# A change to a kernel

A Trainium2 kernel in raw Bass. Each change is traced through the code before it is run; then its result is given, and at the end why.

## The inputs

From the reference program:

~~~python
kernel_name = 'mk_gnn_ffn_d2_gnn_r16_0528b3'
~~~

The reference program's inputs, by name, type and shape:

~~~text
x: float32 [3125, 256]
src: int32 [50000]
dst: int32 [50000]
edge_type_16: int32 [50000]
edge_weight1: float32 [50000, 1]
L0_gnn_weight: float32 [16, 256, 256]
L0_ffn_gate_w: float32 [256, 16]
L0_ffn_gate_b: float32 [16]
L0_ffn_w1: float32 [16, 256, 512]
L0_ffn_w2: float32 [16, 256, 512]
L0_ffn_w3: float32 [16, 512, 256]
L1_gnn_W1: float32 [256, 256]
L1_gnn_a_src1: float32 [8, 32]
L1_gnn_a_dst1: float32 [8, 32]
L1_gnn_b1: float32 [256]
L1_gnn_W2: float32 [256, 256]
L1_gnn_a_src2: float32 [8, 32]
L1_gnn_a_dst2: float32 [8, 32]
L1_gnn_b2: float32 [256]
L1_ffn_sW1: float32 [256, 256]
L1_ffn_sb1: float32 [256]
L1_ffn_sW2: float32 [256, 128]
L1_ffn_sb2: float32 [128]
L1_ffn_sW3: float32 [128, 256]
L1_ffn_sb3: float32 [256]
L1_ffn_eW1: float32 [4, 256, 128]
L1_ffn_eb1: float32 [4, 128]
L1_ffn_eW2: float32 [4, 128, 64]
L1_ffn_eb2: float32 [4, 64]
L1_ffn_eW3: float32 [4, 64, 256]
L1_ffn_eb3: float32 [4, 256]
L1_ffn_gW: float32 [256, 4]
L1_ffn_gb: float32 [4]
~~~

## The kernel

This version passes the check below. Parts that the changes do not touch are left out, as marked.

~~~python
from contextlib import ExitStack
from itertools import islice
import concourse.bass as bass
from concourse import mybir
F32 = mybir.dt.float32
BF16 = mybir.dt.bfloat16
F32R = mybir.dt.float32r
I32 = mybir.dt.int32
U32 = mybir.dt.uint32
ALU = mybir.AluOpType
ACT = mybir.ActivationFunctionType
AX = mybir.AxisListType.X
P = 128
N = 3125
NT = 25
NP = NT * P
E = 50000
EW = 2 * P
ET = 196
S = 224
NS = NT + 1
SU = ET + NT
D = 256
R = 16
BIG = 1.0e30
CH = 8
CC = 2 * CH
NG4 = 4
NCH = S // CH
HW = 33
MSG = 8 * HW
ROW = MSG + 8
HID = 512
MT = (2 * NP + R * (P - 1)) // P
GT = 5
NGR = NT // GT
NG = 8
LAG = 7
GS = 4
# ... lines 40 to 45 stand in the diff
    def __init__(self, sem):
        self.sem = sem
        self.n = 0
    def put(self, ins):
        ins.then_inc(self.sem, 1)
        self.n += 1
        return self.n
# ... lines 53 to 60 left out
def build(nc, a, out):
    with ExitStack() as ctx:
        def sb(name, shape, dt=F32):
            return ctx.enter_context(nc.sbuf_tensor(name, shape, dt))
        def sem(name):
            return ctx.enter_context(nc.semaphore(name))
        def sems(name, n):
            return [sem(f"{name}{i}") for i in range(n)]
        def dram(name, shape, dt=F32):
            return nc.dram_tensor(name, shape, dt, kind="Internal").ap()
        vec, act, ten, pool, sync = nc.vector, nc.scalar, nc.tensor, nc.gpsimd, nc.sync
        PS = ctx.enter_context(nc.psum_tensor("banks", [P, 8, 512], F32))
        B = [PS[:, i, :] for i in range(8)]
        XS = dram("xs", [1 + NP, D])
        YS = dram("ys", [2 * KTH + MT * P, D])
        TR = dram("tr", [NP * R, D])
        HT = [dram(f"ht{i}", [NP, ROW]) for i in range(2)]
        names = ("src", "dst", "rel", "nrm")
        SE = {k: dram("se_" + k, [ET, EW], F32 if k == "nrm" else I32) for k in names}
        RD = dram("rd", [S, EW])
        DLD = dram("dld", [S, EW], BF16)
# ... lines 82 to 85 left out
        XT = sb("XT", [P, 2, NP])
        ident = sb("ident", [P, P])
        iorow = sb("iorow", [P, P])
        iocol = sb("iocol", [P, 1])
        iorowb = sb("iorowb", [P, P], BF16)
        onec = sb("onec", [P, 1])
        epsc = sb("epsc", [P, 1])
        ioi = sb("ioi", [P, P], I32)
        ioc = sb("ioc", [P, 1], I32)
        ios = sb("ios", [P, 4], I32)
        idx1T = sb("idx1T", [P, 512], I32)
        srcT = sb("srcT", [P, 512], I32)
        nrmT = sb("nrmT", [P, 512])
# ... lines 99 to 109 stand in the diff
            pass
        with nc.sbuf_tensor("below", [P, PARTS2_AT], F32):
            with nc.sbuf_tensor("parts2", [P, PARTS2], F32R) as parts2:
                pass
        arena = sb("arena", [P, ARENA])
        top = [0]
        def take(n, dt=F32):
            v = arena[:, top[0]:top[0] + n]
            top[0] += n
            assert top[0] <= ARENA, top[0]
            return v if dt == F32 else v.bitcast(dt)
# ... lines 121 to 126 left out
        dv, ac, pl = Own(sem("own_dve")), Own(sem("own_act")), Own(sem("own_pool"))
# ... lines 128 to 133 left out
        k_io, k_id, k_ok = sem("k_io"), sem("k_id"), sem("k_ok")
# ... lines 135 to 163 left out
        def dve_norm(L, before, keep=None, after=None):
            for g in range(NGR + 1):
# ... lines 166 to 181 left out
                for i in range((g - 1) * GT, g * GT):
                    if keep is None and i > 3:
                        vec.wait_ge(tp_ok, L + i - 3)
                    dst = xn[:, i % 4, :] if keep is None else keep[:, i, :]
# ... lines 186 to 197 left out
        def pe_norm(L, keep=None, then=None):
# ... lines 199 to 211 left out
        def act_norm(L, then=None):
# ... lines 213 to 240 left out
        flagf = take(2)
# ... lines 242 to 246 left out
        RW, RL = 125, 400
        ahead = [take(RL, dt=I32)[0:RW] for _ in range(2)]
        worse = take(RL)[0:RW]
        top[0] = base1
# ... lines 251 to 255 left out
        tf = take(2)
        ti = take(2, dt=I32)
        df = take(2)
        d128 = take(2)
        drow = take(EW)
        diag = take(2 * P).rearrange("p (g c) -> p g c", g=2)
# ... lines 262 to 268 stand in the diff
        tabs = [(i1, idx1T), (sf, srcT), (rows["nrm"], nrmT), (dl, dlT), (ne[:, :, 1:EW + 1], laT)]
        d_w, d_tr = sems("d_w", 4), sems("d_tr", 2)
        wh_ok, wl_ok = sem("wh_ok"), sem("wl_ok")
# ... lines 272 to 278 stand in the diff
        tr_rows = TR.rearrange("(n r) d -> n (r d)", r=R)
        def sp_weights():
# ... lines 281 to 285 left out
            sync.dma_start(ahead[0], a["dst"].rearrange("(p j) -> p j", j=RL)).then_inc(d_ch, 16)
            sync.dma_start(ahead[1][0:RW - 1, :], a["dst"][1:E - RL + 1].rearrange("(p j) -> p j", j=RL)).then_inc(d_ch, 16)
            sync.dma_start(ahead[1][RW - 1:RW, 0:RL - 1], a["dst"][E - RL + 1:E].rearrange("(p j) -> p j", p=1)).then_inc(d_ch, 16)
            sync.dma_start(ahead[1][RW - 1:RW, RL - 1:RL], a["dst"][E - 1:E].rearrange("(p j) -> p j", p=1)).then_inc(d_ch, 16)
        def act_weights():
            for g in range(4):
                q = slice(4 * g, 4 * g + 4)
                act.wait_ge(d_w[g], 32)
                act.copy(whi[:, :, q, :], wraw[:, :, q, :]).then_inc(wh_ok, 1)
# ... lines 295 to 326 left out
        def pe_rows(i):
            c = i % NX
            ten.wait_ge(xl_ok, i + 1)
            for j in range(8):
# ... lines 331 to 343 left out
                for n, (x, k, w) in enumerate(terms):
                    mm = ten.matmul(B[b][:, :], x[c][:, k, :], w[:, k, 2 * j:2 * j + 2, :].rearrange("p r d -> p (r d)"),
# ... lines 346 to 370 left out
        top[0] = base_sort
        VB = 3136
# ... lines 373 to 384 stand in the diff
            eng.load([reg], flagi[0:1, 0:1])
            with eng.If_ne(reg, 0):
                eng.wait_ge(d_tr[0], 64)
                eng.wait_ge(d_tr[1], 64)
                body()
        def pool_sort():
            for k in names:
                pool.dma_start(raw[k], inputs[k].rearrange("(p j) -> p j", j=RL)).then_inc(s_in, 16)
            pool.iota(Vi, [[1, VB]], base=0, channel_multiplier=0).then_inc(s_io, 1)
            pool.wait_ge(s_pos, 5)
            pool.wait_ge(d_cp, 192)
            for j in range(RL):
                pool.indirect_dma_start(REC, bass.IndirectOffsetOnAxis(ap=pi[:, j:j + 1], axis=0), recv["dst"][:, j, :],
                                        None).then_inc(s_rec, 16)
            pool.wait_ge(s_rec, 16 * RL)
            pool.dma_start(recv["dst"].rearrange("p j k -> p (j k)"),
                           REC.rearrange("(p j) k -> p (j k)", j=RL)).then_inc(s_back, 16)
            pool.wait_ge(s_raw, 4)
# ... lines 403 to 409 stand in the diff
                ten.wait_ge(s_hi, RL) if t == 0 else ten.wait_ge(s_wd, t)
                ten.matmul(B[6][:, 0:448], ones0, H[:, c:c + 448], start=True, stop=True)
                ten.matmul(B[7][:, 0:448], upper0, H[:, c:c + 448], start=True, stop=True).then_inc(s_mm, 1)
            ten.wait_ge(s_raw, 4)
        def dve_sort():
            own = Own(sem("sort_own"))
            def step(ins):
                vec.wait_ge(own.sem, own.put(ins))
            vec.wait_ge(s_in, 64)
            vec.wait_ge(s_io, 1)
            step(vec.memset(H, 0.0))
            step(vec.memset(carry, 0.0))
            step(vec.tensor_copy(Kf, raw["dst"]))
            step(vec.tensor_copy(V, Vi))
            for j in range(RL):
                vec.scalar_tensor_tensor(H[0:RW], V[0:RW], Kf[:, j:j + 1], H[0:RW], ALU.is_equal, ALU.add).then_inc(s_hi, 1)
# ... lines 426 to 441 left out
            for n, k in enumerate(names):
                vec.tensor_copy(recv[k][:, :, n], raw[k]).then_inc(s_pos, 1)
            vec.wait_ge(s_pos, 5)
            vec.wait_ge(s_back, 16)
            for n, k in enumerate(names):
                vec.tensor_copy(raw[k], recv[k][:, :, n]).then_inc(s_raw, 1)
        def pe_tables(i):
            if i == 2:
                ten.wait_ge(k_ok, WORSE)
                ten.matmul(B[7][0:1, 0:1], flagf[0:RW, 0:1], ones0[0:RW, 0:1], start=True, stop=True).then_inc(e_pe, 1)
            elif i == 3:
                unsorted(ten, pe_sort)
            elif i == 4:
                ten.wait_ge(k_ok, DIAG)
                for g in range(2):
                    ten.matmul(B[6][:, g * P:(g + 1) * P], ones0, diag[:, g, :], start=True, stop=True).then_inc(e_pe, 1)
# ... lines 458 to 463 stand in the diff
                    b = 6 + n % 2
                    if n == 0:
                        ten.wait_ge(q_ok, 9)
                    if n > 1:
                        ten.wait_ge(tb_ok, n - 1)
                    for g in range(4):
                        mm = ten.transpose(B[b][:, g * P:(g + 1) * P], src[:, g // 2, g % 2 * P:(g % 2 + 1) * P], ident[:, :])
                    mm.then_inc(e_pe, 1)
        def dve_tables(i):
            def step(ins):
                vec.wait_ge(dv.sem, dv.put(ins))
            if i == 2:
                vec.wait_ge(e_pe, 1)
                vec.tensor_copy(flagi[0:1, :], B[7][0:1, 0:1]).then_inc(k_ok, 1)
# ... lines 478 to 483 stand in the diff
                vec.wait_ge(d_rw, 32)
                step(vec.tensor_copy(ff, fi))
                step(vec.scalar_tensor_tensor(ff, sio, float(P), ff, ALU.mult, ALU.add))
                for g in range(2):
                    vec.tensor_scalar(diag[:, g, :], ident[:, :], ff[:, g:g + 1], None, ALU.mult).then_inc(k_ok, 1)
            elif i == 4:
                vec.wait_ge(e_pe, 3)
# ... lines 491 to 496 stand in the diff
                vec.tensor_scalar(df, df, float(NT), None, ALU.min).then_inc(k_ok, 1)
                vec.wait_ge(k_ok, SHIFT)
                dv.put(vec.tensor_scalar(d128, df, float(P), None, ALU.mult))
            elif i == 5:
                vec.wait_ge(e_pe, 5)
# ... lines 502 to 514 stand in the diff
                vec.tensor_copy(dlb, dl).then_inc(q_ok, 1)
                vec.tensor_tensor(ne[:, :, 1:EW], dl[:, :, 1:EW], dl[:, :, 0:EW - 1], ALU.not_equal).then_inc(q_ok, 1)
                vec.wait_ge(q_ok, 8)
                vec.tensor_scalar(rr, ne[:, :, 0:EW], -BIG, None, ALU.mult).then_inc(q_ok, 1)
            elif i == 7:
                for n, (src, dst) in enumerate(tabs):
                    vec.wait_ge(e_pe, 6 + n)
                    vec.tensor_copy(dst[:, :].rearrange("p (g s a) -> p g a s", g=2, a=2),
                                    B[6 + n % 2].rearrange("p (g a s) -> p g a s", g=2, a=2)).then_inc(tb_ok, 1)
        def pool_tables():
            unsorted(pool, pool_sort)
            pool.wait_ge(d_cp, 192)
# ... lines 527 to 534 stand in the diff
                                            bass.IndirectOffsetOnAxis(ap=ti[0:m, g:g + 1], axis=0)).then_inc(d_rw, 16)
        def sp_tables(i):
            if i == 7:
                sync.wait_ge(q_ok, 9)
                for src, dst in ((rr, RD), (dlb, DLD)):
                    sync.dma_start(dst[0:P, :], src[:, 0, :]).then_inc(d_dl, 16)
                    sync.dma_start(dst[P:S, :], src[0:S - P, 1, :]).then_inc(d_dl, 16)
# ... lines 542 to 556 left out
                dve_tables(i)
        def bank(eng, name):
# ... lines 559 to 607 stand in the diff
                    n = s % NG
                    if s >= NG:
                        vec.wait_ge(gm_ok, (s - NG) // GS + 1)
                    for h in range(2):
                        q = 2 * s + h
                        vec.tensor_scalar(OHr[:, n, h, :], iorow[:, :], dlT[:, q:q + 1], nrmT[:, q:q + 1], ALU.is_equal,
                                          ALU.mult).then_inc(oh_r, 1)
                if s >= LAG:
                    q = s - LAG
                    if q % CH == 0:
                        xo.load(q)
                    if q:
                        vec.wait_ge(ga_ok, q)
                    o = xf[:, bass.ds(xo.at(q), D)]
# ... lines 622 to 628 stand in the diff
        top[0] = LATER
        wx2 = [take(2 * 272).rearrange("p (k c) -> p k c", k=2) for _ in range(2)]
        bb2 = [take(D) for _ in range(2)]
        tad = take((NS + CH) * 8)
        raw_at = top[0]
# ... lines 634 to 649 left out
        top[0] = base0
# ... lines 651 to 668 left out
        both, sums, first = ([take(n * R) for n in (HALF, NT - HALF)] for _ in range(3))
# ... lines 670 to 687 left out
        top[0] = max(top[0], ix_at + NT * P + NT * 2 * MT)
# ... lines 689 to 705 left out
        def step(ins):
            vec.wait_ge(dv.sem, dv.put(ins))
# ... lines 708 to 726 left out
        def dve_route(b, t0, t1):
# ... lines 728 to 733 left out
            io = rows_of(iorow[:, 0:R], n)
# ... lines 735 to 829 left out
        def pe_routing():
            def logits(i):
# ... lines 832 to 835 left out
                for k in range(2):
                    mm = ten.matmul(B[b][:, n * R:(n + 1) * R], XT[:, k, i * P:(i + 1) * P], gw[:, k, :], start=(k == 0),
# ... lines 838 to 842 left out
            for b in range(2):
                mm = ten.matmul(B[4][:, 0:R], ones, last(b).rearrange("p r o -> p (r o)"), start=(b == 0), stop=(b == 1))
# ... lines 845 to 847 left out
            for k in range(2):
                ten.wait_ge(ix_ok, 2 * k + 2)
                for i in range(NT):
                    mm = ten.matmul(B[0][:, 0:2 * MT], ohp[:, k, i, :], ohj[:, k, i, :], start=(k == 0 and i == 0),
# ... lines 852 to 953 left out
        def pe_up(j):
# ... lines 955 to 957 left out
            for bank, W, done, used in ((c, W1, u1_ok, si_ok), (2 + c, W2, u2_ok, hd_ok)):
                if j > 1:
                    ten.wait_ge(used, j - 1)
                for h in range(4):
                    for k in range(2):
                        mm = ten.matmul(B[bank][:, h * P:(h + 1) * P], W[b][:, k, h * P:(h + 1) * P], xTt[c][:, k, :],
                                        start=(k == 0), stop=(k == 1))
                mm.then_inc(done, 1)
        def pe_down(j):
# ... lines 967 to 972 left out
            for n, (x, w, h) in enumerate(terms):
                mm = ten.matmul(B[4 + c][:, 0:D], x[c][:, h * P:(h + 1) * P], w[c][:, h, :], start=(n == 0), stop=(n == 11))
# ... lines 975 to 1030 left out
        def dve_combine(g):
            vec.wait_ge(d_cb[g % 2], 32 * (g // 2 + 1))
            for i in range(g * GT, g * GT + GT):
                y = YB[g % 2][:, :, i % GT, :]
                step(vec.scalar_tensor_tensor(X[:, i, :], y[:, 0], m8[:, i, 0:1], X[:, i, :], ALU.mult, ALU.add))
                vec.scalar_tensor_tensor(X[:, i, :], y[:, 1], m8[:, i, 1:2], X[:, i, :], ALU.mult, ALU.add).then_inc(cb_ok, 1)
# ... lines 1037 to 1043 stand in the diff
        acc3 = ACC.rearrange("p (n c) -> p n c", c=HW)
        NW_ = NS + CH
# ... lines 1046 to 1050 left out
        ft = take(NW_ * 8)
        TB = take(NW_ * 24, dt=BF16)
# ... lines 1053 to 1064 stand in the diff
        assert top[0] <= LATER, (top[0], LATER)
        O = [Gall[:, i * 5 * D:(i + 1) * 5 * D].rearrange("p (t c) -> p t c", c=D) for i in range(3)]
        O2 = [Gall[:, (3 + i) * 5 * D:(4 + i) * 5 * D].rearrange("p (t c) -> p t c", c=D) for i in range(3)]
        LOW = NT * R + NT * 8
        mo_ = Offsets(vec, rm, 8, (NS - 1) * 8)
# ... lines 1070 to 1085 stand in the diff
            return min(CH, SU - c * CH)
        def pe_project(L):
            def go(i):
# ... lines 1089 to 1093 left out
                for k in range(2):
                    mm = ten.matmul(B[b][:, 0:272], XT[:, k, i * P:(i + 1) * P], wx2[L][:, k, :], start=(k == 0), stop=(k == 1))
                mm.then_inc(pm_ok, 1)
            return go
        def act_project(L):
            def go(i):
# ... lines 1100 to 1103 left out
                if n:
                    act.wait_ge(d_ht[b], 16 * n)
                act.wait_ge(pm_ok, NT * L + i + 1)
                act.copy(hst[:, b, 0:MSG].rearrange("p (h c) -> p h c", c=HW)[:, :, 0:32],
                         B[b][:, 0:D].rearrange("p (h c) -> p h c", c=32)).then_inc(p2_ok, 1)
                act.copy(hst[:, b, MSG:ROW], B[b][:, D:D + 8]).then_inc(p2_ok, 1)
                act.copy(tad[:, i * 8:(i + 1) * 8], B[b][:, D + 8:D + 16]).then_inc(pj_ok, 1)
            return go
        def sp_project(L):
            for i in range(NT):
                sync.wait_ge(p2_ok, 2 * (NT * L + i + 1))
                sync.dma_start(HT[L][i * P:(i + 1) * P, :], hst[:, i % 4, :]).then_inc(d_ht[i % 4], 16)
# ... lines 1116 to 1130 stand in the diff
                if c > 1:
                    sync.wait_ge(scan_ok, k - 1)
                sync.dma_start(rep[b], RD[c * CH:(c + 1) * CH, :].rearrange("s (o c) -> s o c", o=1)
                               .to_broadcast([CH, 8, EW])).then_inc(d_rep[b], 16)
                if c > 1:
# ... lines 1136 to 1149 stand in the diff
                    act.wait_ge(oh_ok, k - 1)
                    act.wait_ge(mx_ok, k - 1)
                for j in range(CC):
                    q = c * CC + j
# ... lines 1154 to 1156 left out
            def widen(c):
                b, k = c % 2, L * NCH + c
                act.wait_ge(ob_ok, k + 1)
                if c > 1:
                    act.wait_ge(half_ok, turn(L, c - 2))
                act.copy(OH[b], OHb[b]).then_inc(oh_ok, 1)
            masks(0)
            for i in range(-2, NCH):
                n, q = i + 1, i + 2
                if 0 <= q < NCH:
                    scores(q)
                if 0 <= n < NCH:
                    if n:
                        act.wait_ge(f_in, L * (NCH - 1) + n)
                        act.activation(fc, fc, ACT.Exp).then_inc(f_ok, 1)
                    widen(n)
                    act.wait_ge(x_in, L * NCH + n + 1)
                    act.activation(EX[n % 2], EE, ACT.Exp).then_inc(x_ok, 1)
                if q + 1 < NCH and q >= 0:
                    masks(q + 1)
# ... lines 1177 to 1187 stand in the diff
                ten.wait_ge(sp_ok, k + 1)
                ten.wait_ge(ot_ok, k + 1)
                if c:
# ... lines 1191 to 1197 stand in the diff
                b, k = c % 2, L * NCH + c
                ten.wait_ge(scan_ok, k + 1)
                for n in range(2):
                    t = ten.transpose(B[7][:, EW + n * 8 * CH:EW + (n + 1) * 8 * CH], SC[:, n * P:(n + 1) * P],
                                      ident[0:8 * CH, 0:8 * CH])
# ... lines 1203 to 1207 left out
                for j in range(CC):
                    n = 25 * (j // 2)
                    mm = ten.matmul(B[6][:, n:n + 25], OHb[b][:, j, :], SB[:, j, 0:25], start=(j % 2 == 0), stop=(j % 2 == 1))
                mm.then_inc(mx_ok, 1)
            def products(c, j0, j1):
                b, k = c % 2, L * NCH + c
                for j in range(j0, min(j1, steps_of(c))):
                    n, t = j % 4, SU * L + c * CH + j
                    ten.wait_ge(w_ok, CH * k + j + 1)
                    if j == 0:
# ... lines 1218 to 1225 stand in the diff
                c, n, q = i, i + 1, i + 2
                c_on, n_on, q_on = (0 <= k < NCH for k in (c, n, q))
                if q_on:
                    last = scores(q)
                if n_on:
                    to_.load(n * CH)
# ... lines 1232 to 1235 left out
                last.then_inc(half_ok, 1)
                if q_on:
                    maxima(q)
                if n_on:
                    products(n, 0, 4).then_inc(pr_ok, 1)
        def thirds(place, src, rest, last, n):
            def put(go, ready):
                ins = go()
                ins.wait_op(dv.sem, ready, "sem-ge")
                return ins
# ... lines 1246 to 1257 left out
        def dve_gat(L):
# ... lines 1259 to 1324 left out
            def values(c):
# ... lines 1326 to 1341 left out
                state["max"] = after_own(vec.tensor_copy(Mo, M[:, bass.ds(mo_.at(c * CH), 8)]), state["max"])
                yield
                for j in range(CH):
                    if j == 0:
                        vec.wait_ge(vv_ok, k + 1)
                    o = M[:, bass.ds(mo_.at(c * CH + j), 8)]
                    state["max"] = after_own(vec.tensor_tensor(o, o, VV[:, j, :], ALU.max), state["max"])
                    yield
            def weights_of(c):
# ... lines 1351 to 1357 stand in the diff
                for t in (16, 32):
                    vec.wait_ge(dv.sem, v)
# ... lines 1360 to 1368 left out
                vec.tensor_tensor(e4, e4, pe[:, :, :, 40:48], ALU.subtract).then_inc(ee_ok, 1)
                yield
                vec.wait_ge(ee_ok, k + 1)
                vec.tensor_scalar(EE, EE, 0.0, None, ALU.min).then_inc(x_in, 1)
# ... lines 1373 to 1384 stand in the diff
                if c:
                    vec.wait_ge(f_ok, L * (NCH - 1) + c)
                    vec.wait_ge(ad_ok, SU * L + c * CH)
                    o = ACC[:, bass.ds(ao_.at(c * CH), MSG)].rearrange("p (h c) -> p h c", c=HW)
                    f = fc.rearrange("p (h o) -> p h o", o=1).to_broadcast([P, 8, HW])
                    state["rescaled"] = dv.put(vec.tensor_tensor(o, o, f, ALU.mult))
            state["max"] = dv.put(vec.memset(M, -BIG))
            first = dv.put(vec.memset(lo_, 0.0))
            for _ in thirds(lambda t: TB3[:, :, 16 * t:16 * t + 8], heads_of(tad), heads_of(ft), dv.sem, first):
# ... lines 1394 to 1468 left out
        top[0] = base0
# ... lines 1470 to 1478 left out
        top[0] = PARTS2_AT
# ... lines 1480 to 1486 left out
        rel = [nrmT, dlT, laT, srcT[:, :].bitcast(F32)]
# ... lines 1488 to 1490 left out
        at = raw_at
# ... lines 1492 to 1553 left out
        def pe_last_norm():
            def logits(i):
                terms = [(x, k, w) for x, w in ((xhi3, 0), (xhi3, 1), (xlo3, 0)) for k in range(2)]
                for n, (x, k, w) in enumerate(terms):
                    mm = ten.matmul(B[0][:, i * 4:(i + 1) * 4], x[:, k, i * P:(i + 1) * P], gWp[w][:, k, :], start=(n == 0),
                                    stop=(n == 5))
                mm.then_inc(lg_ok, 1)
            for i in range(NT):
# ... lines 1562 to 1564 left out
                src = xn[:, i % 4, :]
# ... lines 1566 to 1571 left out
        def dve_gates():
# ... lines 1573 to 1583 left out
            io = iorow[:, 0:8].rearrange("p (o r) -> p o r", o=1).to_broadcast([P, NT, 8])
# ... lines 1585 to 1611 left out
        def pe_unit(tc, n):
# ... lines 1613 to 1615 left out
            if n == ROWS:
                if tc == 0:
                    ten.wait_ge(wg_ok, 1)
                for i in range(nn // P):
                    mm = ten.transpose(unit_bank(m)[0:8, i * P:(i + 1) * P], wts[:, tc * 4 + i, :], ident[:, :])
# ... lines 1621 to 1624 left out
            if n in PAIR:
                q = n - PAIR[0]
                ten.wait_ge(v_ok, UNITS * tc + ROWS + 1)
                for w, end in ((wTh, 0), (wTl, 1)):
                    mm = ten.matmul(B[(7, 0)[q]][:, 0:nn], sel[0:8, q].rearrange("p h c -> p (h c)"), w[tc % 2][0:8, 0:nn],
# ... lines 1630 to 1633 left out
            for j, ((wh, wl), (xh, xl)) in enumerate(parts_):
                ten.matmul(unit_bank(m)[:, 0:nn], wh, xh, start=(j == 0), stop=False)
                ten.matmul(unit_bank(m)[:, 0:nn], wh, xl, start=False, stop=False)
                mm = ten.matmul(unit_bank(m)[:, 0:nn], wl, xh, start=False, stop=(j == 1))
# ... lines 1638 to 1679 left out
        def pe_outputs(tc):
            ten.wait_ge(l_ok, lows(tc, PAIR[1]))
            for q in range(width(tc) // P):
# ... lines 1683 to 1689 left out
                for n, ((xh, xl), (wh, wl)) in enumerate(pairs):
                    ten.matmul(o, xh, wh, start=(n == 0), stop=False)
                    ten.matmul(o, xh, wl, start=False, stop=False)
                    mm = ten.matmul(o, xl, wh, start=False, stop=(n == 3))
# ... lines 1694 to 1864 left out
~~~

## The check

Each version is built for the chip and then run in the instruction-level simulator with its race detector on. The run must end, and the outputs must be finite and agree with the reference within bounds. A version can fail by a data race, a semaphore race, a deadlock, NaN or inf, wrong values, a read of memory that it has not written, or a refusal by the build. The simulator fills memory that was never written with NaN and refuses most reads of bytes that still belong to an earlier tile.

## Change 1, to the kernel above

~~~diff
--- before.py
+++ after.py
@@ -40,6 +40,9 @@
 NW = 3
 HALF = 15
 NX = 3
+RB = 40
+RG = 25
+GIVEN0 = (4 - RG) % 4
 KTH = 4096
 WHOLE = 12582912.0
 class Own:
@@ -99,11 +102,13 @@
         dlT = sb("dlT", [P, 512])
         laT = sb("laT", [P, 512])
         doff = {m: sb(f"doff{m}", [1, S], I32) for m in (8, 48, D, MSG)}
+        slot_r, slot_g, need = (sb(n, [1, S], I32) for n in ("slot_r", "slot_g", "need"))
+        given = sb("given", [1, 64], I32)
         bns = sb("bns", [P, 10, 6])
         mv = sb("mv", [P, NT, 2])
         rstd = sb("rstd", [P, NT])
         xn = sb("xn", [P, 4, D])
-        ARENA = 34344
+        ARENA = 34296
         PARTS = 2 * 2 * R * D + 2 * NX * 2 * P
         PARTS2_AT, PARTS2 = 12216, 16234
         with nc.sbuf_tensor("parts", [P, PARTS], F32R) as parts:
@@ -262,7 +267,10 @@
         junk = take(EW)
         def pair(n, dt=F32):
             return take(n, dt=dt).rearrange("p (g c) -> p g c", g=2)
-        rows = {k: pair(512, F32 if k == "nrm" else I32) for k in names}
+        by_step = ("dst", "nrm")
+        rows = {k: pair(512, F32 if k == "nrm" else I32) for k in by_step}
+        by_block = {k: pair(512, I32) for k in ("src", "rel")}
+        brow, bmod = take(S)[0:1], take(S)[0:1]
         i1, sf, dl = pair(512), pair(512), pair(512)
         dlb = pair(256, BF16)
         ne, rr = pair(2 * (EW + 1)), pair(512)
@@ -272,7 +280,7 @@
         d_cp, d_ch = sem("d_cp"), sem("d_ch")
         xl_ok, tm_ok, ev_ok = sem("xl_ok"), sem("tm_ok"), sem("ev_ok")
         e_pe, ti_ok, d_rw, d_dl = (sem(n) for n in ("e_pe", "ti_ok", "d_rw", "d_dl"))
-        tb_ok, q_ok = sem("tb_ok"), sem("q_ok")
+        tb_ok, q_ok, rb_ok, d_rb = sem("tb_ok"), sem("q_ok"), sem("rb_ok"), sem("d_rb")
         inputs = {"src": a["src"], "dst": a["dst"], "rel": a["edge_type_16"], "nrm": a["edge_weight1"].rearrange("e o -> (e o)")}
         full = (ET - 1) * EW
         rest = E - full
@@ -373,12 +381,12 @@
         V, H, cur, hits = (take(VB) for _ in range(4))
         Vi = hits.bitcast(I32)
         raw = {k: take(RL, dt=(F32 if k == "nrm" else I32))[0:RW] for k in names}
-        Kf, pf = take(RL)[0:RW], take(RL)[0:RW]
+        Kf, pf = (xn.rearrange("p a d -> p (a d)")[0:RW, i * RL:(i + 1) * RL] for i in range(2))
         pi = pf.bitcast(I32)
         carry = take(2)
         recv = {k: (H if k == "nrm" else H.bitcast(I32))[0:RW, 0:4 * RL].rearrange("p (j k) -> p j k", k=4) for k in names}
-        s_in, s_rec, s_back, s_se, s_io, s_hi, s_mm, s_pos, s_raw, s_wd = (sem("sort_" + n) for n in (
-            "in", "rec", "back", "se", "io", "hist", "mm", "pos", "raw", "used"))
+        s_in, s_rec, s_back, s_se, s_io, s_hi, s_mm, s_pos, s_raw, s_wd, s_end = (sem("sort_" + n) for n in (
+            "in", "rec", "back", "se", "io", "hist", "mm", "pos", "raw", "used", "end"))
         def unsorted(eng, body):
             eng.wait_ge(k_ok, FLAG)
             reg = eng.alloc_register("unsorted")
@@ -403,7 +411,8 @@
             for k in names:
                 pool.dma_start(SE[k].rearrange("t c -> (t c)")[0:E].rearrange("(p j) -> p j", j=RL), raw[k]).then_inc(s_se, 16)
             pool.wait_ge(s_se, 64)
-            pool.memset(flagf[:, 1:2], 0.0)
+            pool.memset(flagf[:, 1:2], 0.0).then_inc(s_end, 1)
+            pool.wait_ge(s_end, 1)
         def pe_sort():
             ten.wait_ge(k_id, UPPER)
             for t, c in enumerate(range(0, VB, 448)):
@@ -458,6 +467,8 @@
             elif i == 5:
                 ten.wait_ge(k_ok, SHIFT)
                 for g in range(2):
+                    ten.matmul(B[7][0:1, EW + g * P:EW + (g + 1) * P], tf[:, g:g + 1], ident[:, :], start=True, stop=True)
+                for g in range(2):
                     ten.matmul(B[7][0:1, g * P:(g + 1) * P], df[:, g:g + 1], ident[:, :], start=True, stop=True).then_inc(e_pe, 1)
             elif i == 7:
                 for n, (src, dst) in enumerate(tabs):
@@ -478,6 +489,8 @@
             elif i == 3:
                 unsorted(vec, dve_sort)
                 vec.memset(fi, 1000000).then_inc(k_ok, 1)
+                for k in by_block:
+                    vec.memset(by_block[k][:, 1, :], 0).then_inc(rb_ok, 1)
                 n0 = dv.put(vec.tensor_copy(sio, ios[:, 0:2]))
                 vec.wait_ge(dv.sem, n0)
                 n1 = dv.put(vec.tensor_scalar(thr, sio, float(P), float(P), ALU.mult, ALU.add))
@@ -491,6 +504,11 @@
                 for g in range(2):
                     step(vec.tensor_scalar(junk[:, 0:ET], B[6][:, 0:ET], thr[:, g:g + 1], None, ALU.is_lt, ALU.add,
                                            accum_out=cnt0[:, g:g + 1]))
+                n = (ET - GIVEN0 + 3) // 4
+                first = bmod[0:1, 0:n]
+                step(vec.tensor_scalar(first, B[6][0:1, GIVEN0:ET:4], 1.0 / P, 0.5 / P - 0.5, ALU.mult, ALU.add))
+                step(vec.tensor_scalar(first, first, WHOLE, None, ALU.add))
+                dv.put(vec.tensor_scalar(given[:, 0:n], first, -WHOLE, None, ALU.add))
                 step(vec.tensor_scalar(tf, cnt0, -1.0, 0.0, ALU.add, ALU.max))
                 vec.tensor_copy(ti, tf).then_inc(ti_ok, 1)
                 step(vec.tensor_tensor(df, sio, tf, ALU.subtract))
@@ -502,13 +520,26 @@
                 step(vec.tensor_copy(drow[0:1, :], B[7][0:1, 0:EW]))
                 for m in doff:
                     dv.put(vec.tensor_scalar(doff[m][:, :], drow[0:1, 0:S], float(m), None, ALU.mult))
-                for k in names:
+                for k in by_step:
                     vec.memset(rows[k][:, 1, :], 0.0 if k == "nrm" else 0).then_inc(ti_ok, 1)
                 vec.memset(ne[:, :, 0:1], 1.0).then_inc(q_ok, 1)
                 vec.memset(ne[:, :, EW:EW + 1], 1.0).then_inc(q_ok, 1)
-                vec.wait_ge(d_rw, 160)
-                vec.scalar_tensor_tensor(i1, rows["src"], float(R), rows["rel"], ALU.mult, ALU.add).then_inc(q_ok, 1)
-                vec.tensor_copy(sf, rows["src"]).then_inc(q_ok, 1)
+                step(vec.tensor_copy(brow, B[7][0:1, EW:EW + S]))
+                step(vec.tensor_scalar(bmod, brow, 1.0 / RG, 0.5 / RG - 0.5, ALU.mult, ALU.add))
+                step(vec.tensor_scalar(bmod, bmod, WHOLE, None, ALU.add))
+                step(vec.tensor_scalar(bmod, bmod, -WHOLE, None, ALU.add))
+                step(vec.scalar_tensor_tensor(bmod, bmod, -float(RG), brow, ALU.mult, ALU.add))
+                step(vec.tensor_scalar(slot_g[:, :], bmod, float(2 * ROW), None, ALU.mult))
+                step(vec.tensor_scalar(bmod, brow, 1.0 / RB, 0.5 / RB - 0.5, ALU.mult, ALU.add))
+                step(vec.tensor_scalar(bmod, bmod, WHOLE, None, ALU.add))
+                step(vec.tensor_scalar(bmod, bmod, -WHOLE, None, ALU.add))
+                step(vec.scalar_tensor_tensor(bmod, bmod, -float(RB), brow, ALU.mult, ALU.add))
+                dv.put(vec.tensor_scalar(slot_r[:, :], bmod, float(2 * D), None, ALU.mult))
+                dv.put(vec.tensor_scalar(need[:, :], brow, 1.0, None, ALU.add))
+                vec.wait_ge(d_rb, 64)
+                vec.scalar_tensor_tensor(i1, by_block["src"], float(R), by_block["rel"], ALU.mult, ALU.add).then_inc(q_ok, 1)
+                vec.tensor_copy(sf, by_block["src"]).then_inc(q_ok, 1)
+                vec.wait_ge(d_rw, 96)
                 for g in range(2):
                     vec.tensor_scalar(dl[:, g, :], rows["dst"][:, g, :], d128[:, g:g + 1], None, ALU.subtract).then_inc(q_ok, 1)
                 vec.wait_ge(q_ok, 6)
@@ -527,8 +558,12 @@
             pool.wait_ge(k_ok, FIRSTS)
             pool.dma_start(fi[:, 0:1], SE["dst"][0:P, 0:1], allow_slow_non_contiguous=True).then_inc(d_rw, 16)
             pool.dma_start(fi[0:ET - P, 1:2], SE["dst"][P:ET, 0:1], allow_slow_non_contiguous=True).then_inc(d_rw, 16)
-            pool.wait_ge(ti_ok, 5)
-            for k in names:
+            pool.wait_ge(rb_ok, 2)
+            for k in by_block:
+                pool.dma_start(by_block[k][:, 0, :], SE[k][0:P, :]).then_inc(d_rb, 16)
+                pool.dma_start(by_block[k][0:ET - P, 1, :], SE[k][P:ET, :]).then_inc(d_rb, 16)
+            pool.wait_ge(ti_ok, 3)
+            for k in by_step:
                 for g in range(2):
                     m = P if g == 0 else S - P
                     pool.indirect_dma_start(rows[k][0:m, g, :], None, SE[k],
@@ -559,49 +594,65 @@
             return [[eng.alloc_register(f"{name}{k}_{i}") for i in range(CH)] for k in range(2)]
         class Offsets:
             def __init__(self, eng, regs, mult, most):
-                self.eng, self.regs, self.mult, self.most = eng, regs, mult, most
+                self.eng, self.regs, self.most = eng, regs, most
+                self.table = doff[mult] if mult in doff else slot_g
             def load(self, s0):
-                self.eng.load(self.regs[(s0 // CH) % 2], doff[self.mult][0:1, s0:s0 + CH])
+                self.eng.load(self.regs[(s0 // CH) % 2], self.table[0:1, s0:s0 + CH])
             def at(self, s):
                 return self.eng.snap(self.regs[(s // CH) % 2][s % CH], min_val=0, max_val=self.most)
-        rv, rm, rt, rp = bank(vec, "rv"), bank(vec, "rm"), bank(vec, "rt"), bank(ten, "rp")
+        rv, rm, rt, rp, rw = bank(vec, "rv"), bank(vec, "rm"), bank(vec, "rt"), bank(ten, "rp"), bank(ten, "rw")
+        rg, ra = bank(vec, "rg"), bank(act, "ra")
         top[0] = base0
-        Gr = take(NG * 2 * D).rearrange("p (n a d) -> p n a d", n=NG, a=2)
         OHr = take(NG * 2 * P).rearrange("p (n a d) -> p n a d", n=NG, a=2)
-        top[0] = max(top[0], 16384)
-        zer = take(D)
+        Gr = take(RB * 2 * D)
+        zer = arena[:, 16384:16384 + D]
         xf = X[:, :, :].rearrange("p t d -> p (t d)")
         xo = Offsets(vec, rv, D, (NS - 1) * D)
         d_g = sems("d_g", NG)
         d_zg, oh_r, gm_ok, ga_ok = (sem(n) for n in ("d_zg", "oh_r", "gm_ok", "ga_ok"))
+        ld_ok = sem("ld_ok")
+        landed = ten.alloc_register("landed")
         def pool_gather():
             pool.wait_ge(tb_ok, 1)
             pool.wait_ge(tm_ok, 8 * NT)
             pool.wait_ge(d_tr[0], 32 * 13)
             pool.wait_ge(d_tr[1], 32 * 12)
-            for s in range(SU):
-                n = s % NG
-                if s >= NG:
-                    pool.wait_ge(gm_ok, (s - NG) // GS + 1)
+            for b in range(ET):
+                if b % 4 == 0 and b + 3 >= RB:
+                    pool.wait_ge(gm_ok, (b + 3 - RB + NT - 1) // GS + 1)
+                if b % 4 == 0 and b > 4:
+                    pool.wait_ge(ld_ok, b - 4)
                 for h in range(2):
-                    q = 2 * s + h
-                    pool.indirect_dma_start(Gr[:, n, h, :], None, TR,
-                                            bass.IndirectOffsetOnAxis(ap=idx1T[:, q:q + 1], axis=0)).then_inc(d_g[n], 16)
+                    q, o = 2 * b + h, (2 * (b % RB) + h) * D
+                    pool.indirect_dma_start(Gr[:, o:o + D], None, TR,
+                                            bass.IndirectOffsetOnAxis(ap=idx1T[:, q:q + 1], axis=0)).then_inc(d_g[b % NG], 16)
+        def sp_block(k, b):
+            before = k * (ET // NG + (b % NG < ET % NG))
+            sync.wait_ge(d_g[b % NG], 32 * (before + b // NG + 1))
+            sync.sem_inc(ld_ok, 1)
+        def sp_landed():
+            for b in range(ET):
+                sp_block(0, b)
         def pe_gather():
             ten.wait_ge(ev_ok, 8 * NT)
+            ten.wait_ge(tb_ok, 1)
             for s in range(SU):
-                n = s % NG
-                ten.wait_ge(d_g[n], 32 * (s // NG + 1))
+                n, k, i = s % NG, (s // CH) % 2, s % CH
+                if i == 0:
+                    ten.load(rp[k], slot_r[0:1, s:s + CH])
+                    ten.load(rw[k], need[0:1, s:s + CH])
+                ten.reg_alu(landed, rw[k][i], 1, ALU.max)
+                ten.wait_ge(ld_ok, landed)
                 ten.wait_ge(oh_r, 2 * s + 2)
                 if s >= NG:
                     ten.wait_ge(ga_ok, s - NG + 1)
-                ten.matmul(B[n][:, 0:D], OHr[:, n, 0, :], Gr[:, n, 0, :], start=True, stop=False)
-                mm = ten.matmul(B[n][:, 0:D], OHr[:, n, 1, :], Gr[:, n, 1, :], start=False, stop=True)
+                for h in range(2):
+                    o = ten.snap(rp[k][i], min_val=0, max_val=(RB - 1) * 2 * D)
+                    mm = ten.matmul(B[n][:, 0:D], OHr[:, n, h, :], Gr[:, h * D:][:, bass.ds(o, D)], start=(h == 0), stop=(h == 1))
                 if s % GS == GS - 1 or s == SU - 1:
                     mm.then_inc(gm_ok, 1)
         def dve_gather():
             vec.wait_ge(tm_ok, 8 * NT)
-            vec.memset(zer, 0.0).then_inc(k_ok, 1)
             vec.wait_ge(tb_ok, 4)
             for s in range(SU + LAG):
                 if s < SU:
@@ -622,7 +673,9 @@
                     ins = vec.tensor_tensor(o, o, B[q % NG][:, 0:D], ALU.add)
                     ins.wait_op(gm_ok, q // GS + 1, "sem-ge")
                     ins.then_inc(ga_ok, 1)
+            vec.memset(zer, 0.0).then_inc(k_ok, 1)
         def sp_gather():
+            sp_landed()
             sync.wait_ge(k_ok, ZEROS)
             sync.dma_start(XS[0:1, :], zer[0:1, :]).then_inc(d_zg, 16)
         LATER = ARENA - 5600
@@ -1037,7 +1090,7 @@
             vec.wait_ge(cb_ok, g * GT + GT)
         top[0] = base0
         rep = [idx1T[0:8 * CH, i * EW:(i + 1) * EW].bitcast(F32) for i in range(2)]
-        AS, SC = xn[:, 0, 0:P], xn[0:8 * CH, 1, :]
+        AS, SC = [xn[:, 0, i * P:(i + 1) * P] for i in range(2)], xn[0:8 * CH, 1, :]
         SM, EE, VV = (v.rearrange("p (s c) -> p s c", c=8) for v in (xn[:, 2, 0:P], xn[:, 3, 0:P], nrmT[:, 0:8 * CH]))
         EX = [nrmT[:, (1 + i) * P:(2 + i) * P].rearrange("p (s c) -> p s c", c=8) for i in range(2)]
         ACC = take(NS * MSG)
@@ -1053,12 +1106,12 @@
         TB3 = TB.rearrange("p (n c) -> p n c", c=48)
         tmid = take(CH * 8)
         O_AT = top[0]
-        Gall = take(NG4 * CC * ROW)
-        G = [Gall[:, i * CC * ROW:(i + 1) * CC * ROW].rearrange("p (s c) -> p s c", c=ROW) for i in range(NG4)]
+        Gall = take(RG * 2 * ROW + CH * 2 * MSG)
+        WG = Gall[:, RG * 2 * ROW:].rearrange("p (s a c) -> p s a c", s=CH, a=2)
         xtf = XT[:, :, :].rearrange("p k n -> p (k n)")
         OH = [xtf[:, i * CC * P:(i + 1) * CC * P].rearrange("p (s c) -> p s c", c=P) for i in range(2)]
         OT = [xtf[:, (4 + i) * CC * P // 2:(5 + i) * CC * P // 2].bitcast(BF16) for i in range(2)]
-        hst = G[3].rearrange("p s c -> p (s c)")[:, 0:4 * ROW].rearrange("p (b c) -> p b c", b=4)
+        hst = Gall[:, 24 * 2 * ROW:26 * 2 * ROW].rearrange("p (b c) -> p b c", b=4)
         SB = take(CC * 13, dt=BF16).rearrange("p (s c) -> p s c", c=26)
         OHb = [take(CC * P // 2, dt=BF16).rearrange("p (s c) -> p s c", c=P) for _ in range(2)]
         vp = take(CH)
@@ -1070,16 +1123,18 @@
         ao_ = Offsets(vec, rv, MSG, (NS - 1) * MSG)
         tb_ = Offsets(vec, rt, 48, (NS - 1) * 48)
         to_ = Offsets(ten, rp, 48, (NS - 1) * 48)
-        d_rep, d_ot, d_gat, d_ht = sems("d_rep", 2), sems("d_ot", 2), sems("d_gat", NG4), sems("d_ht", 4)
+        gv_, ga_ = (Offsets(e, regs, 2 * ROW, (RG - 1) * 2 * ROW) for e, regs in ((vec, rg), (act, ra)))
+        d_rep, d_ot, d_ht = sems("d_rep", 2), sems("d_ot", 2), sems("d_ht", 4)
+        have, more, more2, gone = *(act.alloc_register(n) for n in ("have", "more", "more2")), pool.alloc_register("gone")
+        past, firsts = pool.alloc_register("past"), [pool.alloc_register(f"first{i}") for i in range(16)]
         pm_ok, p2_ok, pj_ok, one_ok = (sem(n) for n in ("pm_ok", "p2_ok", "pj_ok", "one_ok"))
         as_ok, half_ok, scan_ok, back_ok, sm_ok, sb_ok, mx_ok, vv_ok, sp_ok, ee_ok, x_in, x_ok = (sem(n) for n in (
             "as_ok", "half_ok", "scan_ok", "back_ok", "sm_ok", "sb_ok", "mx_ok", "vv_ok", "sp_ok", "ee_ok", "x_in", "x_ok"))
         w_ok, f_in, f_ok, pr_ok, ad_ok, ob_ok, oh_ok, ot_ok = (sem(n) for n in (
             "w_ok", "f_in", "f_ok", "pr_ok", "ad_ok", "ob_ok", "oh_ok", "ot_ok"))
         nm_ok, el_in, el_ok, hd4_ok, at_ok = (sem(n) for n in ("nm_ok", "el_in", "el_ok", "hd4_ok", "at_ok"))
-        def rows_in(L, c):
-            per_layer = (7 * 256, 7 * 256, 7 * 256, 6 * 256 + 160)[c % NG4]
-            return d_gat[c % NG4], L * per_layer + c // NG4 * 256 + (160 if c == NCH - 1 else 256)
+        def block_at(at):
+            return Gall[:, bass.ds(at, 2 * ROW)].rearrange("p (a c) -> p a c", a=2)
         def turn(L, i):
             return L * (NCH + 2) + i + 3
         def steps_of(c):
@@ -1116,15 +1171,20 @@
         def pool_gat(L):
             for b in range(4):
                 pool.wait_ge(d_ht[b], 16 * (L + 1) * (7, 6, 6, 6)[b])
-            for c in range(NCH):
-                for j in range(2 * steps_of(c)):
-                    if c >= NG4 and j == 0:
-                        pool.wait_ge(pr_ok, L * NCH + c - NG4 + 1)
-                    if c >= NG4 and j == 8:
-                        pool.wait_ge(half_ok, turn(L, c - NG4))
-                    q = c * CC + j
-                    pool.indirect_dma_start(G[c % NG4][:, j, :], None, HT[L],
-                                            bass.IndirectOffsetOnAxis(ap=srcT[:, q:q + 1], axis=0)).then_inc(d_gat[c % NG4], 16)
+            for b in range(ET):
+                if b % 4 == 0 and b + 3 >= RG:
+                    n = (b + 4 - RG) // 4
+                    if n % 16 == 0 or b < RG:
+                        pool.load(firsts[n % 16:], given[0:1, n:n - n % 16 + 16])
+                    pool.reg_alu(gone, firsts[n % 16], 1, ALU.max)
+                    pool.reg_alu(past, gone, L * NCH * CH, ALU.add)
+                    pool.wait_ge(w_ok, past)
+                if b % 4 == 0 and b > 4:
+                    pool.wait_ge(ld_ok, ET * (L + 1) + b - 4)
+                for h in range(2):
+                    q, o = 2 * b + h, (2 * (b % RG) + h) * ROW
+                    pool.indirect_dma_start(Gall[:, o:o + ROW], None, HT[L],
+                                            bass.IndirectOffsetOnAxis(ap=srcT[:, q:q + 1], axis=0)).then_inc(d_g[b % NG], 16)
         def sp_gat(L):
             for c in range(NCH):
                 b, k = c % 2, L * NCH + c
@@ -1136,14 +1196,22 @@
                     sync.wait_ge(half_ok, turn(L, c - 3))
                 sync.dma_start(OT[b], DLD[c * CH:(c + 1) * CH, :].rearrange("s c -> (s c)").rearrange("(o n) -> o n", o=1)
                                .to_broadcast([P, CC * P])).then_inc(d_ot[b], 16)
+                for n in range(c * CH, min((c + 1) * CH, ET)):
+                    sp_block(L + 1, n)
         def act_gat(L):
             def scores(c):
                 k = L * NCH + c
-                act.wait_ge(*rows_in(L, c))
-                if c:
-                    act.wait_ge(half_ok, turn(L, c - 3))
-                act.copy(AS.rearrange("p (a s h) -> p s a h", a=2, h=8),
-                         G[c % NG4][:, :, MSG:ROW].rearrange("p (s a) h -> p s a h", a=2)).then_inc(as_ok, 1)
+                ga_.load(c * CH)
+                act.load([have], need[0:1, c * CH + CH - 1:c * CH + CH])
+                act.reg_alu(more, have, 1, ALU.max)
+                act.reg_alu(more2, more, ET * (L + 1), ALU.add)
+                act.wait_ge(ld_ok, more2)
+                if c > 1:
+                    act.wait_ge(half_ok, turn(L, c - 4))
+                    act.wait_ge(ee_ok, k - 1)
+                for j in range(CH):
+                    act.copy(AS[c % 2].rearrange("p (a s h) -> p s a h", a=2, h=8)[:, j],
+                             block_at(ga_.at(c * CH + j))[:, :, MSG:ROW]).then_inc(as_ok, 1)
             def masks(c):
                 b, k = c % 2, L * NCH + c
                 if c > 1:
@@ -1177,11 +1245,11 @@
         def pe_gat(L):
             def scores(c):
                 k = L * NCH + c
-                ten.wait_ge(as_ok, k + 1)
+                ten.wait_ge(as_ok, CH * (k + 1))
                 if c:
                     ten.wait_ge(sm_ok, k)
                 for n in range(2):
-                    t = ten.transpose(B[7][0:8 * CH, n * P:(n + 1) * P], AS[:, n * 8 * CH:(n + 1) * 8 * CH], ident[:, :])
+                    t = ten.transpose(B[7][0:8 * CH, n * P:(n + 1) * P], AS[c % 2][:, n * 8 * CH:(n + 1) * 8 * CH], ident[:, :])
                 return t
             def expand(c):
                 b, k = c % 2, L * NCH + c
@@ -1191,7 +1259,7 @@
                     ten.wait_ge(ee_ok, k)
                 for j in range(CC):
                     t = TB[:, bass.ds(to_.at(c * CH + j // 2), 48)]
-                    mm = ten.matmul(B[4 + j // 8][:, 48 * (j % 8):48 * (j % 8) + 48], OT[b][:, j * P:(j + 1) * P], t,
+                    mm = ten.matmul(B[4 + j % 2][:, 48 * (j // 2):48 * (j // 2) + 48], OT[b][:, j * P:(j + 1) * P], t,
                                     start=True, stop=True)
                 return mm
             def maxima(c):
@@ -1218,8 +1286,8 @@
                         ten.wait_ge(oh_ok, k + 1)
                     if c * CH + j > 3:
                         ten.wait_ge(ad_ok, t - 3)
-                    ten.matmul(B[n][:, 0:MSG], OH[b][:, 2 * j, :], G[c % NG4][:, 2 * j, 0:MSG], start=True, stop=False)
-                    mm = ten.matmul(B[n][:, 0:MSG], OH[b][:, 2 * j + 1, :], G[c % NG4][:, 2 * j + 1, 0:MSG], start=False,
+                    ten.matmul(B[n][:, 0:MSG], OH[b][:, 2 * j, :], WG[:, j, 0, :], start=True, stop=False)
+                    mm = ten.matmul(B[n][:, 0:MSG], OH[b][:, 2 * j + 1, :], WG[:, j, 1, :], start=False,
                                     stop=True)
                 return mm
             for i in range(-2, NCH):
@@ -1351,7 +1419,7 @@
                 k = L * NCH + c
                 pe = PS[:, 4:6, 0:384].rearrange("p b (s c) -> p b s c", c=48)
                 e4 = EE.rearrange("p (b s) c -> p b s c", b=2)
-                g4 = G[c % NG4][:, :, MSG:ROW].rearrange("p (b s) c -> p b s c", b=2)
+                g4 = AS[c % 2].rearrange("p (b s c) -> p b s c", b=2, c=8)
                 vec.wait_ge(half_ok, turn(L, c - 1))
                 v = dv.put(vec.tensor_tensor(e4, pe[:, :, :, 0:8], g4, ALU.add))
                 yield
@@ -1373,12 +1441,13 @@
                 yield
             def weigh(c):
                 k = L * NCH + c
-                g = G[c % NG4]
+                gv_.load(c * CH)
                 vec.wait_ge(x_ok, k + 1)
-                for j in range(0, CC, 2):
-                    gm = g[:, j:j + 2, 0:MSG].rearrange("p s (h c) -> p s h c", c=HW)
-                    ex = EX[c % 2][:, j:j + 2, :].rearrange("p s (h o) -> p s h o", o=1).to_broadcast([P, 2, 8, HW])
-                    vec.tensor_tensor(gm, gm, ex, ALU.mult).then_inc(w_ok, 1)
+                for j in range(CH):
+                    gm = block_at(gv_.at(c * CH + j))[:, :, 0:MSG].rearrange("p a (h c) -> p a h c", c=HW)
+                    ex = EX[c % 2].rearrange("p (a s) h -> p a s h", a=2)[:, :, j, :].rearrange("p a (h o) -> p a h o", o=1)
+                    vec.tensor_tensor(WG[:, j].rearrange("p a (h c) -> p a h c", c=HW), gm, ex.to_broadcast([P, 2, 8, HW]),
+                                      ALU.mult).then_inc(w_ok, 1)
                     yield
             def open_sums(c):
                 ao_.load(c * CH)
~~~

### Trace

1. Hunks in order.
- Constants RB=40, RG=25, GIVEN0=3.
- New [1,S] tables slot_r, slot_g, need, and given [1,64]. ARENA 34344→34296.
- Tables: by_block for src and rel, brow, bmod. Semaphores rb_ok, d_rb.
- Sort: Kf and pf move into xn. s_end follows the last Pool memset.
- PE: two tf matmuls into B[7] columns 256..511.
- DVE: given from B[6], slot_r, slot_g and need from brow, new ti_ok, d_rb and d_rw counts.
- Relational gather: 40-slot ring Gr, ld_ok raised by sync, zer inside Gr and cleared at the end.
- GAT: 25-slot ring in Gall plus WG, AS doubled, expand banks by j%2, Pool gated on w_ok through registers, sp_block calls inside sp_gat.

2. Table counts. ti_ok: ti 1 plus two by_step memsets = 3, as Pool waits. d_rw: 32 + 4·16 = 96. d_rb: 4·16 = 64. q_ok: ne 2, i1, sf, dl 2 = 6, then 7, 8, and rr makes 9. All agree.

3. Do the new tf matmuls upset the e_pe count or the bank? They carry no increment, use disjoint columns and accumulate nothing. The two df matmuls still bring e_pe to 5. Brow reads B[7][0, 256:480], already complete since PE matmuls finish in order. Closed.

4. Meaning of given. B[6][b] = first dst of block b + 128b, so its floor over 128 is start(b) = b + tile(first of b). The rounding argument is q + (r+0.5)/128 − 0.5, strictly inside q±0.5. Columns 3,7,..,195 give 49 entries. Pool loads given at n=0 (b=24), 16 and 32, the last being 32..47; n reaches 42. In range.

5. Relational ring. At b=40 the wait is gm_ok ≥ (43−40+24)//4+1 = 7, so steps 0..27 are done; block 3 ends at most at step 27. At b=192 it is 179//4+1 = 45, steps through 179, covering block 155. Steps through 27 need blocks ≤27, already allowed. No cycle, no early overwrite.

6. Can d_g mix two blocks? Group b waits ld_ok ≥ b−4, hence blocks through b−5 landed; b..b+3 share semaphores with b−8..b−5. The Trainium skill's DMA page asks for one semaphore per in-flight slot, and that is met. 196 blocks over 8 semaphores give 25 for 0..3 and 24 for the rest, matching `before`.

7. Gr grows in the arena. Pool starts after tm_ok 8·NT, and the table transposes precede the last row matmuls on PE. Table positions depend on left-out bases, so the rr and dlb DMA reads cannot be placed exactly. zer is cleared after the last add, which waited gm_ok 56, itself behind ld_ok. Ordered.

8. Space. Arrays printed: XT 25600, the five 512-column tables 10240, doff 3584, new tables 2944, xn 4096, ARENA 137184, the small ones about 2364: 186012 bytes. X and others are left out, so no full total can be formed. Gall is 13600+4224 = 17824 against 17408; base0 is left out too.

9. AS. Two halves. scores(c) waits half_ok turn(c−4), where PE read chunk c−2, and ee_ok k−1, chunk c−2's subtraction. as_ok rises 8 per chunk and PE waits 8(k+1). Expand puts (s,a) in bank 4+a; AS and EX use the same a-major order. Consistent.

10. WG has only one chunk of slots. Does weigh(c) overwrite what products(c−1) read? weights_of(c) waits half_ok turn(c−1), a PE increment behind products(c−1,0..3) and, by position, products(c−1,4..7). weigh(c) waits x_ok, which follows x_in, which follows weights_of(c). PE completes in order, so this closes. hst starts at 24·544 = 13056, as before, and Pool waits for d_ht.

11. Does Pool's w_ok wait starve score reads? EX(c) follows scores(c+1) on ACT, needing blocks through block(8c+15) ≤ block(8c)+15. Their group needs start of at most block(8c)−6, so at most 8c weighs. That alone is satisfiable.

12. Sync is different: it waits by block number, not by need. In chunk c, after sending rep(c) and OT(c), `for n in range(c * CH, min((c + 1) * CH, ET))` waits for blocks 8c..8c+7 to land. rep(c+1) and OT(c+1) are issued only afterwards. Block 8c+7 lies in Pool group b=8c+4, whose wait is w_ok ≥ start(8c−17) = 8c−17+tile.
- c=3: block 7, tile 0, start 7, while 24 weighs may be done. Fine.
- c=10: block 63, edge 16128, near node 1008, tile 7: 70 ≤ 80. Fine.
- c=20: block 143, edge 36608, near node 2288, tile 17: 160 ≤ 160. Barely.
- c=21: block 151, edge 38656, near node 2416, tile 18: 169 > 168.
- c=22: block 159, near node 2544, tile 19: 178 > 176.
This takes dst spread evenly over 3125 nodes; the draw is not printed.

13. So sync in chunk 21 releases rep(22) only after a weigh of chunk 21. Does that weigh need rep(22)? On PE, turn(20) covers scores(22), and maxima(22) needs scan_ok of 22 before products(21,0). DVE has scan(22) and weights_of(21) ready at that same half_ok, while weigh(21) must sit behind ACT's exponential. DVE issues in order. If scan(22) is placed before weigh(21), it waits for d_rep(22), which sync holds back; sync waits for block 175, Pool waits for w_ok 169, and DVE supplies 168. A cycle. The DVE ordering is in left-out lines; the pipeline shape (PE wants the scan of q before products of n) points to scan first. With weigh first, start ≤ 8c+8 always holds and nothing hangs.

14. In the previous version sync waited on no gather, so this coupling is new. Registers also grow (DVE's four banks are 64 registers); the Trainium skill does not say a limit, so nothing is concluded from that.

15. Weighing. Ring, count and WG reuse checks close. The one open place is sync waiting for blocks ahead of the consumer, while a 25-slot ring cannot admit them once tile exceeds 17. The forecast is a hang late in the first GAT layer, near chunk 21, resting on the likely DVE order. Should weigh come first there, the version would be expected to pass.

Verdict before the run: it deadlocks (chance of passing: 45 in 100).

### Result

The version deadlocked.

~~~text
DeadlockException: Deadlock detected!
simulate(): machine quiescent with 12 timeline(s) still parked — deadlock:
  Core 0: DVE waits for SP, SP waits for PL, PL waits for DVE.
  The program has branches, so an instruction said to be still to come may never run.
  Core 0: DVE is stuck at I-54266 (TensorScalarPtr, kernel.py:1388): d_ot0 (Sem206) is 176 and must be >= 192. SP I-2674 (DMACopy, kernel.py:1197) would add 16, but comes 5 instructions after I-2664, where SP is stuck; 16 more instructions would add to it.
  Core 0: SP is stuck at I-2664 (EventSemaphore): d_g4 (Sem154) is 1440 and must be >= 1472. PL I-7570 (DMACopy, kernel.py:1186) would add 16, but comes 2 instructions after I-7567, where PL is stuck; 53 more instructions would add to it.
  Core 0: PL is stuck at I-7567 (EventSemaphore, just before kernel.py:1186): w_ok (Sem228) is 168 and must be >= 169. DVE I-54331 (TensorTensor, kernel.py:1449) would add 1, but comes 29 instructions after I-54266, where DVE is stuck; 279 more instructions would add to it.
  Core 0: 
~~~

## Trying a fix

Steps 12 and 13 found it. SP's `d_g4` wait for 1472 is block 172 in chunk 21, Pool's group 172 needs `w_ok` 169, and DVE, at 168, waits for `OT(22)` (`d_ot0` 192), unsent behind `sp_block`. Step 13's named block 175 shares that group.

~~~diff
--- before.py
+++ after.py
@@ -627,11 +627,11 @@
                     pool.indirect_dma_start(Gr[:, o:o + D], None, TR,
                                             bass.IndirectOffsetOnAxis(ap=idx1T[:, q:q + 1], axis=0)).then_inc(d_g[b % NG], 16)
-        def sp_block(k, b):
+        def block_in(eng, k, b):
             before = k * (ET // NG + (b % NG < ET % NG))
-            sync.wait_ge(d_g[b % NG], 32 * (before + b // NG + 1))
-            sync.sem_inc(ld_ok, 1)
+            eng.wait_ge(d_g[b % NG], 32 * (before + b // NG + 1))
+            eng.sem_inc(ld_ok, 1)
         def sp_landed():
             for b in range(ET):
-                sp_block(0, b)
+                block_in(sync, 0, b)
         def pe_gather():
             ten.wait_ge(ev_ok, 8 * NT)
@@ -1173,4 +1173,7 @@
                 pool.wait_ge(d_ht[b], 16 * (L + 1) * (7, 6, 6, 6)[b])
             for b in range(ET):
+                if b % 4 == 0 and b > 4:
+                    for n in range(b - 8, b - 4):
+                        block_in(pool, L + 1, n)
                 if b % 4 == 0 and b + 3 >= RG:
                     n = (b + 4 - RG) // 4
@@ -1180,10 +1183,10 @@
                     pool.reg_alu(past, gone, L * NCH * CH, ALU.add)
                     pool.wait_ge(w_ok, past)
-                if b % 4 == 0 and b > 4:
-                    pool.wait_ge(ld_ok, ET * (L + 1) + b - 4)
                 for h in range(2):
                     q, o = 2 * b + h, (2 * (b % RG) + h) * ROW
                     pool.indirect_dma_start(Gall[:, o:o + ROW], None, HT[L],
                                             bass.IndirectOffsetOnAxis(ap=srcT[:, q:q + 1], axis=0)).then_inc(d_g[b % NG], 16)
+            for n in range(ET - 8, ET):
+                block_in(pool, L + 1, n)
         def sp_gat(L):
             for c in range(NCH):
@@ -1197,6 +1200,4 @@
                 sync.dma_start(OT[b], DLD[c * CH:(c + 1) * CH, :].rearrange("s c -> (s c)").rearrange("(o n) -> o n", o=1)
                                .to_broadcast([P, CC * P])).then_inc(d_ot[b], 16)
-                for n in range(c * CH, min((c + 1) * CH, ET)):
-                    sp_block(L + 1, n)
         def act_gat(L):
             def scores(c):
~~~

SP sends each `rep` and `OT` without waiting for a gather. Before its `w_ok` gate for group b, Pool counts blocks through b-5; the weighs behind that gate need scores only through block b-7. The last eight blocks are counted after the loop, so each layer adds 196. Semaphore reuse stays guarded. Risks are `pool.sem_inc`, used on Pool for the first time, the left-out DVE order, and a race or wrong value that the hang hid. Chance of passing: 77 in 100.

The patched version passed the check.

The run confirms that the hang is gone in the simulator, and that `sem_inc` builds on Pool; it was not run on a chip. The patch cures the fault: in `sp_gat`, no `rep` or `OT` copy stands behind a wait for a gather any more. It gives up SP's independent counting, since a landed block is published only when Pool reaches it, for the newest ones behind a `w_ok` gate. No hunk was tested alone. That the weighs behind a gate need no later scores rests partly on left-out DVE lines.

## Why change 1 failed

The rule comes from the code: a wait on one engine's queue must not depend on work that stands behind a later instruction of that same queue.

The kernel before change 1 had no gather wait in `sp_gat`; the waits on `d_gat` stood with the consumer.

Unsatisfiable waits also hang a chip: the Trainium skill's page on debugging hangs names them as a usual cause (not run).

The trace in hindsight. The forecast before the first run was right. Steps 12 and 13 decided it; the value that step 12 computes for block 151 is the one in the message, which also settles the even-spread assumption for that block.

Step 13 has two false details:
- "it waits for d_rep(22)": the message has DVE at `d_ot0`. The `rep` copy of chunk 22 is withheld as well, but is not the wait reported.
- "sync waits for block 175": the unmet wait is for block 172.

Step 13's "scan(22) is placed before weigh(21)" rested on left-out lines. The message shows that a DVE instruction that needs `OT` of chunk 22 precedes the weigh. It does not show whether the scan stands before the weigh as well.

Steps 7, 8 and part of 10 rested on left-out lines. The patched version passed with the lines they concern unchanged, which shows no fault there in this check but does not prove their arguments.

To carry over. When a queue that issues loads is also made to wait for ring-buffer landings, compute at early, middle and last chunks which consumer step frees the awaited slot, and check that this step needs no load standing behind the wait.
